# A change to a kernel

A Trainium2 kernel in raw Bass. Each change is traced through the code before it is run; then its result is given, and at the end why.

## The inputs

From the reference program:

~~~python
kernel_name = 'mk_seq_preln_d1_jaxref_r4_f5af25'
~~~

The reference program's inputs, by name, type and shape:

~~~text
L0_attn_x: float32 [4, 1024, 256]
L0_attn_w_qkv: float32 [256, 3072]
L0_attn_w_conv: float32 [16, 1, 13, 1]
L0_attn_w_fc: float32 [1024, 256]
L0_attn_b_fc: float32 [256]
L0_ffn_router_w: float32 [8, 256]
L0_ffn_w_gate: float32 [8, 512, 256]
L0_ffn_w_up: float32 [8, 512, 256]
L0_ffn_w_down: float32 [8, 256, 512]
~~~

## The kernel

This version passes the check below. Parts that the changes do not touch are left out, as marked.

~~~python
import math
from contextlib import ExitStack
import concourse.bass as bass
from concourse import mybir
F32 = mybir.dt.float32
I32 = mybir.dt.int32
U32 = mybir.dt.uint32
ALU = mybir.AluOpType
ACT = mybir.ActivationFunctionType
AX = mybir.AxisListType.X
P = 128
B, N, D = 4, 1024, 256
H, DH, M = 16, 64, 64
INNER = H * DH
J = H // 2
KD = D // P
RT = N // P
ITERS = 6
# ... lines 19 to 24 left out
NQ = B * J
# ... lines 26 to 45 left out
RINGT = 512
# ... lines 47 to 49 left out
NP2 = NQ // 2
# ... lines 51 to 72 left out
KIND = ["early"] * NEARLY + ["unit"] + (["unit"] * 3 + ["quad", "tile"]) * NX + ["unit"] * (NU - 3 * NX - 1) + ["tile"] * (NT - NX)
ITEMS = [2] * (EBLK // 2) + [1] * (EBLK % 2) + [2 if kind == "unit" else 1 for kind in KIND[NEARLY:]]
ORDER = [KIND[:a].count(kind) for a, kind in enumerate(KIND)]
STEP_OF = [(a, h) for a, n in enumerate(ITEMS) for h in range(n)]
NSTEP = len(STEP_OF)
BLOCK = [sum(ITEMS[:a]) for a in range(len(ITEMS) + 1)]
FIRST = NEARLY
# ... lines 80 to 82 left out
PLACED = [i + 5 for i in DONE[:LATE]] + [QT + 1, QT + 4, QT + 5]
def groups_at(steps, i):
    return [g for g, at_ in enumerate(steps) if at_ == i]
def route_bank(g):
    return (6, 1, 5, 5)[max(0, g - LATE + 1)]
def route_at(g):
    return 0 if g == NG - 1 else 256
def down_bank(a, b):
# ... lines 91 to 98 stand in the diff
    return sum(Q - 1 if KIND[i] == "quad" else 1 for i in range(FIRST, a + 1))
def y_before(i):
    return sum(y_step(m) < i for m in range(MT))
def cvt_count(q):
    return q + 1 + sum(CT * b + RINGT // TO <= q for b in range(B))
def sent_before(g, u, v):
    return sum(HOME[h][0] == u and 0 <= v - HOME[h][1] < GROUPS[h][1] for h in range(g))
class Chain:
# ... lines 107 to 122 left out
def layer(nc, x, w_qkv, wq_t, wk_t, conv_band, w_fc, b_fc, router_t, w_gu, w_down, out):
    with ExitStack() as ctx:
        def sb(name, words):
            return ctx.enter_context(nc.sbuf_tensor(name, [P, words], F32))
# ... lines 127 to 130 left out
        xnt_d = dram("xnt_d", (B, P, KD * PADN))
        xs_d = dram("xs_d", (ZROW + P, ROW))
        mem = sb("mem", 50500)
        def at(start, words):
            return mem[:, start:start + words]
        SQ = NQ * P
        HQ = NQ * M
# ... lines 138 to 145 stand in the diff
                for a in (9 * SQ, 4 * SQ, 4 * SQ + KD * PADN, 4 * SQ + 2 * KD * PADN)]
        xm_at = 4 * SQ + 3 * KD * PADN
        xm = at(xm_at, KD * B * M).rearrange("p (k c) -> p k c", k=KD)
        lead_at = xm_at + KD * B * M
        stats = at(lead_at, B * RT * 6).rearrange("p (b t c) -> p b t c", b=B, t=RT)
        mv = at(lead_at + B * RT * 6, B * RT * 2).rearrange("p (b t c) -> p b t c", b=B, t=RT)
        ve, rs, nb, tmp = (at(lead_at + B * RT * (8 + i), B * RT).rearrange("p (b t) -> p b t", b=B) for i in range(4))
        assert lead_at + B * RT * 12 <= 6 * SQ
        pmx = at(xm_at, 2 * 2 * P).rearrange("p (t c) -> p t c", t=2)
        psum = at(xm_at + 2 * 2 * P, 2 * 2 * P).rearrange("p (t c) -> p t c", t=2)
        sums = at(xm_at + 4 * 2 * P, 2 * 2 * P).rearrange("p (u c) -> p u c", u=2)
        assert xm_at + 6 * 2 * P <= 6 * SQ
# ... lines 158 to 163 stand in the diff
        o = 9 * SQ
        o += KD * PADN
        wqt = at(o, J * D).rearrange("p (j c) -> p j c", j=J); o += J * D
        wkt = at(o, J * D).rearrange("p (j c) -> p j c", j=J)
        wk_at = o
        o += J * D
        wv = at(o, KD * INNER).rearrange("p (k c) -> p k c", k=KD)
        o += KD * INNER
        wfc = at(o, J * D).rearrange("p (j c) -> p j c", j=J)
        e3s = [at(a, RT * 2 * P).rearrange("p (t c) -> p t c", t=RT) for a in (o, SQ, wk_at, o + J * D)]
        ro = o + J * D + 2 * INNER
# ... lines 175 to 179 left out
            return at(ro - words, words).rearrange(f"p ({' '.join(names)}) -> p {' '.join(names)}",
                                                   **dict(zip(names[1:], dims[1:])))
        ab, t1, t2, hot, pos = (routing(G, E) for _ in range(5))
        gap, gap_exp, one_hot, cnt, both = (routing(2, G, E) for _ in range(5))
        top = routing(2, G)
        first_e = routing(G)[:, :]
        weight, slot = routing(2, G), routing(2, G)
# ... lines 187 to 193 stand in the diff
        xbs = [at(a, RT * D).rearrange("p (t c) -> p t c", t=RT) for a in (0, HQ, 9 * SQ + KD * PADN + 3 * J * D,
                                                                            9 * SQ + KD * PADN + 4 * J * D)]
        wqk = at(SQ, KD * 2 * INNER).rearrange("p (k c) -> p k c", k=KD)
        w_gu_s = at(0, E * KD * 2 * F).rearrange("p (e k g f) -> p e k g f", e=E, k=KD, g=2)
        pm = at(2 * SQ, NQ * D).rearrange("p (b j c) -> p b j c", b=B, j=J)
        g1 = at(4 * SQ, B * KD * INNER).rearrange("p (b k h c) -> p b k h c", b=B, k=KD, h=H)
        g1c = at(4 * SQ, B * KD * INNER).rearrange("p (b k c) -> p b k c", b=B, k=KD)
        cvt = at(6 * SQ, J * RINGT).rearrange("p (j c) -> p j c", j=J)
        xd = at(7 * SQ, 2 * G * 2 * ROW).rearrange("p (u v c w) -> p u v c w", u=2, v=G, c=2)
        band = at(7 * SQ + 2 * G * 2 * ROW, H * TO).rearrange("p (h c) -> p h c", h=H)
        xr = at(8 * SQ + HQ, XR * D).rearrange("p (u c) -> p u c", u=XR)
        x1t = at(8 * SQ + HQ + XR * D, G * KD * P).rearrange("p (v k c) -> p v k c", v=G, k=KD)
        assert HQ + XR * D + G * KD * P <= SQ
        bfc = sb("bfc", D)[:, :]
        logits = sb("logits", G * E).rearrange("p (v e) -> p v e", v=G)
        lgt = sb("lgt", P)[:, :]
        rwide = sb("rwide", KD * 4 * E)
# ... lines 211 to 213 left out
        xnt2 = [at(9 * SQ + (KD * PADN + J * D) * u, KD * PADN).rearrange("p (k n) -> p k n", k=KD) for u in range(2)]
        x1_at = 9 * SQ + 2 * KD * PADN + J * D
        x1 = at(x1_at, X1 * D).rearrange("p (u c) -> p u c", u=X1)
        assert x1_at + X1 * D <= 9 * SQ + KD * PADN + 4 * J * D + J * D
# ... lines 218 to 222 left out
        ys = at(o, YRING * D).rearrange("p (u c) -> p u c", u=YRING); o += J * D
        xst = at(o, 4 * KD * P).rearrange("p (u k c) -> p u k c", u=2, k=KD); o += 4 * KD * P
        sil = at(o, 2 * F).rearrange("p (u c) -> p u c", u=2)
        xs_e = at(x1_at + X1 * D, EBLK * ROW).rearrange("p (u c) -> p u c", u=EBLK)
        assert XRING * ROW <= 2 * G * 2 * ROW and x1_at + X1 * D + EBLK * ROW <= 9 * SQ + KD * PADN + 4 * J * D
        hid = ex[:, 0].rearrange("p (u c) -> p u c", u=2)
        hidt = ex[:, 1, 0:F].rearrange("p (f c) -> p f c", f=4)
        w_d_c = at(7 * SQ + 2 * G * 2 * ROW, (Q - 1) * 4 * D).rearrange("p (q f c) -> p q f c", q=Q - 1, f=4)
        assert 2 * G * 2 * ROW + (Q - 1) * 4 * D <= 2 * SQ
        wgu_x = [at(a, KD * 2 * F).rearrange("p (k g f) -> p k g f", k=KD, g=2) for a in (9 * SQ, x1_at)]
# ... lines 233 to 239 stand in the diff
        validf = sb("validf", 4)
        rw = sb("rw", KD * E)
        small = sb("small", 512)
        mx = small[:, 96:128]
        sm = small[:, 128:160]
        ri = small[:, 160:192]
        zz = small[:, 192:200]
# ... lines 247 to 252 left out
        idx = sb("idx", 2 * G * 2).rearrange("p (u v c) -> p u v c", u=2, v=G)
# ... lines 254 to 257 left out
        before = small[:, 248:312].rearrange("p (e f) -> p e f", e=E)
        mx2, sm2s, ri2 = (small[:, 288 + 32 * i:320 + 32 * i] for i in range(3))
        assert TAB * E <= 256
        t_tau, u_eid, u_row, t_eid, t_row, c_eid, c_row = (sb(f"tab{i}", TAB) for i in range(7))
        early = sb("early", 2)
        n_pad = sb("n_pad", E)
        half_to = sb("half_to", 8).rearrange("p (u q) -> p u q", u=4)
        tokid = sb("tokid", G * 2).rearrange("p (v c) -> p v c", v=G)
        run = sb("run", E)
        pad = sb("pad", ROW)
        ps = ctx.enter_context(nc.psum_tensor("ps", [P, 8 * 512], F32))
        def bank(i, n=1):
            return ps[:, i * 512:(i + n) * 512]
        S = {}
        def s(name):
            if name not in S:
                S[name] = sem(name)
            return S[name]
        def wait_alone(eng, name, count):
            eng.wait_ge(s(name), count)
            eng.sem_inc(s("passed"), 1)
# ... lines 279 to 286 left out
        def _(sp):
            for b in range(B):
                for hf in range(2):
                    ts = slice(RT // 2 * hf, RT // 2 * (hf + 1))
# ... lines 291 to 294 left out
            sp.dma_start(wqt, wq_t.rearrange("(j p) c -> p j c", p=P)).then_inc(s("w_in"), 16)
            sp.dma_start(rw[:, :].rearrange("p (k e) -> p k e", k=KD),
                         router_t.rearrange("(k p) e -> p k e", p=P)).then_inc(s("w_in"), 16)
# ... lines 298 to 312 left out
            def first_rows():
                sp.wait_ge(s("c2_sim"), 3 * CT)
                sp.wait_ge(s("d_early"), 1)
                e = sp.value_load(early[0:1, 0:1].bitcast(I32), min_val=0, max_val=E - 1)
                sp.dma_start(wgu_e, w_gu[bass.ds(e, 1)].rearrange("o k p g f -> p (o k) g f")).then_inc(s("e_w_in"), 16)
                for u in range(2):
                    for v in range(G):
                        sp.wait_ge(s(f"d_sc{u}{v}"), 32 * sent_before(EARLY + 1, u, v))
                r = sp.value_load(early[0:1, 1:2].bitcast(I32), min_val=0, max_val=(E - 1) * REGION)
                sp.dma_start(xs_e, xs_d[bass.ds(r, EROWS), :].rearrange("(u p) c -> p u c", p=P)).then_inc(s("e_xs_in"), 16)
            sp.wait_ge(s("c1_ut"), NP2 - 3)
            sp.dma_start(wfc, w_fc.rearrange("(j p) c -> p j c", p=P)).then_inc(s("w_in"), 16)
            sp.wait_ge(s("c1_sim"), 2 * NP2)
            sp.dma_start(band, conv_band.rearrange("h p c -> p h c")).then_inc(s("band_in"), 16)
            sp.dma_start(bfc, b_fc.rearrange("(o c) -> o c", o=1).to_broadcast([P, D])).then_inc(s("bfc_in"), 16)
# ... lines 328 to 334 stand in the diff
            for i in range(QT + 4):
                m = y_tile(i - 1)
                if m is not None:
                    store_rows(m)
                    if m + XR < MT:
                        residual_rows(m + XR)
                    if m % 8 == 7:
# ... lines 342 to 350 left out
                if i == PLACED[EARLY] + 2:
                    first_rows()
# ... lines 353 to 362 left out
            def item_rows(a):
# ... lines 364 to 373 left out
                if KIND[a] == "quad":
# ... lines 375 to 389 left out
        def _(pool):
# ... lines 391 to 395 left out
            ch.link(pool.affine_select(out=sums16, in_=sums16, compare_op=ALU.is_ge, fill=0.0,
                                       base=0, pattern=[[-(N // M), RT]], channel_multiplier=1))
            ch.link(pool.affine_select(out=sums16, in_=sums16, compare_op=ALU.is_ge, fill=0.0,
                                       base=N // M - 1, pattern=[[N // M, RT]], channel_multiplier=-1))
            for halo in xnts:
                ch.link(pool.memset(halo[:, :, 0:HALO], 0.0))
                ch.link(pool.memset(halo[:, :, HALO + N:PADN], 0.0))
# ... lines 403 to 409 stand in the diff
            ch.link(pool.affine_select(out=tri[:, :], in_=ones[:, :], compare_op=ALU.is_gt, fill=0.0,
                                       base=0, pattern=[[1, P]], channel_multiplier=-1))
            ch.link(pool.affine_select(out=validf[:, 0:1], in_=validf[:, 0:1], compare_op=ALU.is_ge, fill=0.0,
                                       base=-HALO, pattern=[[0, 1]], channel_multiplier=1))
            ch.link(pool.affine_select(out=validf[:, 1:2], in_=validf[:, 1:2], compare_op=ALU.is_ge, fill=0.0,
                                       base=LAST + HALO - 1, pattern=[[0, 1]], channel_multiplier=-1))
            ch.link(pool.memset(shift[:, :], 0.0))
# ... lines 417 to 440 left out
            for n in range(4 * ITERS):
                gs = slice(8 * (n % 4), 8 * (n % 4) + 8)
                if n < 4:
                    pool.wait_ge(s("i_y0"), n + 1)
                else:
                    pool.wait_ge(s("i_yu"), n - 3)
                pool.tensor_tensor(less[:, gs], y_of[:, gs], eye_shift.unsqueeze(1).to_broadcast([P, 8, M]), ALU.subtract)\
                    .then_inc(s("i_less"), 1)
# ... lines 449 to 453 left out
            pool.tensor_tensor(band, band, shift[:, :].unsqueeze(1).to_broadcast([P, H, TO]), ALU.add)\
                .then_inc(s("band_ok"), 1)
            pool.wait_ge(s("bfc_in"), 16)
            def weigh(q):
# ... lines 458 to 461 left out
                pool.tensor_tensor(a1[:, u], ex[:, u].rearrange("p (h c) -> p h c", h=H),
                                   ri[:, 16 * u:16 * u + 16].unsqueeze(2).to_broadcast([P, H, M]),
# ... lines 464 to 499 left out
            for a in range(FIRST, len(ITEMS)):
                for r in range(BLOCK[a - 1] if a > FIRST else 0, BLOCK[a]):
                    pool.wait_ge(s(f"m_sc{r % YRING}"), 16 * stores(r))
                for r in range(BLOCK[a], BLOCK[a + 1]):
                    wait_alone(pool, "m_y", r + 1)
                    rows = xs[:, (r - EBLK) % XRING]
                    if KIND[a] == "quad":
# ... lines 507 to 512 left out
        def _(act):
            act.wait_ge(s("a_consts"), 1)
            act.activation(zz[:, 6:7], ident[:, 0:1], ACT.Identity, bias=ident[:, 1:2], scale=ident[:, 2:3])
            def normalise(b):
                act.wait_ge(s("a_rs"), b + 1)
                for t in ACT_ROWS[b]:
                    act.activation(xna[:, b, t], xbs[b][:, t], ACT.Identity, bias=nb[:, b, t:t + 1], scale=rs[:, b, t:t + 1])\
                       .then_inc(s("a_xn_act"), 1)
            def columns_out(b):
                for n, ts in enumerate(CHUNKS):
# ... lines 523 to 525 left out
                    for k in range(KD):
                        c = 6 * b + 2 * n + k
                        act.wait_ge(s("a_tp"), c + 1)
                        product = bank(c % 8)[:, 0:len(ts) * (P + RT)].rearrange("p (t c) -> p t c", t=len(ts))
                        at_ = HALO + P * ts[0]
                        act.activation(xnts[b][:, k, at_:at_ + P * len(ts)].rearrange("p (t c) -> p t c", t=len(ts)),
                                       product[:, :, 0:P], ACT.Copy).then_inc(s("a_xnt"), 1)
                        lm = M * b + RT * ts[0]
                        act.activation(xm[:, k, lm:lm + RT * len(ts)].rearrange("p (t c) -> p t c", t=len(ts)),
                                       product[:, :, P:P + RT], ACT.Copy).then_inc(s("a_xnt"), 1)
# ... lines 536 to 541 left out
            for j in range(J):
                act.wait_ge(s("b_lm"), 2 * j + 1)
                act.activation(q_p[:, j], bank(2 * j % 8)[:, 0:B * M], ACT.Copy, scale=DH ** -0.5 / (N // M))\
                   .then_inc(s("b_q"), 1)
            for n in range(2 * KD * 2):
                k, j = n // 4, 2 * (n % 4)
                act.wait_ge(s("c1_g3mm"), n + 1)
                for i in range(2):
                    act.activation(g3[:, :, k, 2 * (j + i)], bank(2 * (n % 4))[:, 256 * i:256 * i + 256].rearrange("p (b c) -> p b c", b=B),
                                   ACT.Copy).then_inc(s("c1_g3a"), 1)
            def c1_raw(p):
# ... lines 553 to 556 left out
                act.activation(e3s[m % 4][:, 4 * h:4 * h + 4], bank(2 * h, 2).rearrange("p (t c) -> p t c", t=4), ACT.Copy)\
# ... lines 558 to 561 left out
            def c1_tokens_out(m):
# ... lines 563 to 565 left out
                act.activation(utb, bank(6).rearrange("p (k c) -> p k c", k=KD), ACT.Copy).then_inc(s("c1_utb"), 1)
            def sim2_exp(b):
                act.wait_ge(s("b_sub"), b + 1)
                act.activation(sm2[:, J * b:J * b + J], sm2[:, J * b:J * b + J], ACT.Exp).then_inc(s("b_exp"), 1)
            def first_values(g):
                act.wait_ge(s("b_scale"), 1)
                act.wait_ge(s("i_y0mm"), g + 1)
                act.activation(y_of[:, 8 * g:8 * g + 8], bank(g).rearrange("p (q c) -> p q c", q=8), ACT.Identity,
# ... lines 574 to 588 stand in the diff
            sim2_exp(0)
            sim2_exp(1)
            c1_raw(3)
            c1_raw(4)
            c1_exp(0)
            c1_raw(5)
            c1_exp(1)
            for m in range(1, NP2):
                c1_tokens_out(m - 1)
                if m + 1 < NP2:
                    c1_exp(m + 1)
                if m + 2 < NP2:
# ... lines 601 to 603 left out
                    sim2_exp(3)
                if m + 2 < NP2:
                    c1_raw(2 * m + 5)
                if m == NP2 - 2:
                    for g in range(4):
                        first_values(g)
            for g in range(3):
                first_rows(g)
# ... lines 612 to 626 stand in the diff
                act.wait_ge(s("c2_g1mm"), n + 1)
                for i in range(2):
# ... lines 629 to 640 stand in the diff
                act.wait_ge(s("c2_rs"), g + 1)
                if sent_before(g, u, v):
                    act.wait_ge(s(f"d_sc{u}{v}"), 32 * sent_before(g, u, v))
                act.activation(xd[:, u, v, :, 0:D], x1[:, m % X1].unsqueeze(1).to_broadcast([P, 2, D]), ACT.Identity,
                               bias=nbg[:, u, v:v + 1], scale=rsg[:, u, v:v + 1]).then_inc(s("c2_norm"), 1)
            def norm_columns(g, h):
                act.wait_ge(s("c2_tp"), PAIRS[g] + h + 1)
                if g >= 1:
                    act.wait_ge(s("c2_lgmm"), LOGITS[g])
                act.activation(x1t[:, 2 * h:2 * h + 2], bank(7).rearrange("p (v k c) -> p v k c", v=2, k=KD), ACT.Copy)\
                   .then_inc(s("c2_x1t"), 1)
            def conv_out(q):
# ... lines 653 to 658 left out
                first = min(rows, RINGT - at_)
                product = bank(4, 2).rearrange("p (j c) -> p j c", j=J)
                act.activation(cvt[:, :, at_:at_ + first], product[:, :, 0:first], ACT.Copy).then_inc(s("c2_cvt"), 1)
                if first < rows:
                    act.activation(cvt[:, :, 0:rows - first], product[:, :, first:rows], ACT.Copy).then_inc(s("c2_cvt"), 1)
# ... lines 664 to 666 left out
            def gap_exponentials(g):
                n = GROUPS[g][1]
                act.wait_ge(s("d_hot"), g + 1)
                act.activation(gap_exp[:, :, 0:n], gap[:, :, 0:n], ACT.Exp, scale=-1.0).then_inc(s("d_exp"), 1)
            def rows_transposed(a):
# ... lines 672 to 675 left out
                act.activation(xst[:, a % 2, :, 0:n * P], bank(7)[:, 0:KD * n * P].rearrange("p (k c) -> p k c", k=KD), ACT.Copy)\
# ... lines 677 to 682 left out
            def later_down_weights(a):
                if ORDER[a] == 0:
                    act.wait_ge(s("d_rest"), 2)
                for q in range(1, Q):
                    e = act.value_load(c_eid[0:1, Q * ORDER[a] + q:Q * ORDER[a] + q + 1].bitcast(I32), min_val=0, max_val=E - 1)
                    if q == 1 and ORDER[a] >= 1:
                        act.wait_ge(s("m_down"), BLOCK[max(b for b in range(a) if KIND[b] == "quad") + 1])
                    act.activation(w_d_c[:, q - 1], w_d_s[:, e], ACT.Copy).then_inc(s("m_quad"), 1)
            def inner_columns(n):
                a = STEP_OF[n][0]
                act.wait_ge(s("m_ht"), ORDER[a] + 1)
                if ORDER[a] >= 1:
                    act.wait_ge(s("m_down"), BLOCK[max(b for b in range(a) if KIND[b] == "quad") + 1])
                act.activation(hidt, bank(5).rearrange("p (f c) -> p f c", f=4), ACT.Copy).then_inc(s("m_quad"), 1)
# ... lines 697 to 727 left out
            for n in range(BLOCK[FIRST], NSTEP):
                gate_out(n)
                a, h = STEP_OF[n]
                if KIND[STEP_OF[n - 1][0]] == "quad":
# ... lines 732 to 734 left out
                if KIND[a] == "quad":
                    later_down_weights(a)
        @block.vector
        def _(dve):
# ... lines 739 to 751 left out
            def normalise(b):
                dve.wait_ge(s("a_rs"), b + 1)
                for t in range(RT):
                    if t not in ACT_ROWS[b]:
                        dve.tensor_scalar(xna[:, b, t], xbs[b][:, t], mv[:, b, t, 0:1], rs[:, b, t:t + 1],
                                          ALU.subtract, ALU.mult).then_inc(s("a_xn_dve"), 1)
# ... lines 758 to 763 left out
            for k in range(KD):
                c = 6 * B - KD + k
                dve.wait_ge(s("a_tp"), c + 1)
                product = bank(c % 8)[:, 0:len(ts) * (P + RT)].rearrange("p (t c) -> p t c", t=len(ts))
                at_ = HALO + P * ts[0]
                dve.tensor_copy(xnts[B - 1][:, k, at_:at_ + P * len(ts)].rearrange("p (t c) -> p t c", t=len(ts)),
                                product[:, :, 0:P]).then_inc(s("a_xnt_dve"), 1)
                lm = M * (B - 1) + RT * ts[0]
                dve.tensor_copy(xm[:, k, lm:lm + RT * len(ts)].rearrange("p (t c) -> p t c", t=len(ts)),
                                product[:, :, P:P + RT]).then_inc(s("a_xnt_dve"), 1)
            for j in range(J):
# ... lines 775 to 797 left out
            def c1_less_max(m):
                e3 = e3s[m % 4]
                dve.wait_ge(s("c1_bc"), m + 1)
                dve.tensor_tensor(e3, e3, bank(5)[:, 0:2 * P].unsqueeze(1).to_broadcast([P, RT, 2 * P]), ALU.subtract)\
# ... lines 802 to 816 left out
            def c1_values(m):
# ... lines 818 to 820 left out
                for i in range(2):
                    n = 2 * m + i
                    dve.tensor_scalar(v3[:, n], bank(7)[:, i * M:(i + 1) * M], r3[:, u + i:u + i + 1], None, ALU.mult)\
                       .then_inc(s("c1_v3"), 1)
            def sim2_less_max(b):
                sl = slice(J * b, J * b + J)
                dve.wait_ge(s("b_sim2"), b + 1)
                pg = bank(6 + b % 2).rearrange("p (q c) -> p q c", q=J)
                ch.link(dve.tensor_reduce(mx2[:, sl], pg, AX, ALU.max))
                dve.tensor_tensor(sm2[:, sl], pg, mx2[:, sl].unsqueeze(2).to_broadcast([P, J, M]), ALU.subtract)\
                   .then_inc(s("b_sub"), 1)
            def sim2_weigh(b):
                sl = slice(J * b, J * b + J)
# ... lines 834 to 836 left out
                dve.tensor_tensor(zt[:, sl], sm2[:, sl], ri2[:, sl].unsqueeze(2).to_broadcast([P, J, M]),
# ... lines 838 to 855 left out
            for m in range(1, NP2):
                if m + 1 < NP2:
# ... lines 858 to 861 left out
                if m + 2 < NP2:
                    c1_first_max(m + 2)
                if m == 4:
                    dve.wait_ge(s("b_cols"), 1)
                    dve.tensor_reduce(zz[:, 1:2], bank(7)[:, 0:NQ], AX, ALU.max).then_inc(s("b_sums"), 1)
                c1_inverse_sums(m - 1)
                c1_values(m - 1)
                if m + 2 < NP2:
# ... lines 870 to 874 left out
                if m + 1 < NP2:
                    c1_sums(m + 1)
                if m == 4:
                    dve.wait_ge(s("b_a"), B)
                    ch.link(dve.tensor_reduce(mx2, zt, AX, ALU.add))
                    dve.tensor_reduce(zz[:, 0:1], mx2, AX, ALU.max).then_inc(s("b_sums"), 1)
                if m == 9:
                    dve.wait_ge(s("b_gmax"), 1)
                    ch.link(dve.tensor_tensor(zz[:, 0:1], zz[:, 2:3], zz[:, 3:4], ALU.mult))
# ... lines 884 to 909 stand in the diff
                for i in range(2):
# ... lines 911 to 924 stand in the diff
            ch.link(dve.tensor_copy(run[:, :], ebase))
            def rows_out(m):
                u = m % X1
                dve.wait_ge(s("c2_y"), m + 1)
                dve.wait_ge(s("c2_xrb"), m + 1)
                if m >= X1:
                    dve.wait_ge(s(f"x1_out{u}"), 16 * (m // X1))
# ... lines 932 to 951 left out
            ch.link(dve.tensor_copy(rwx, rw[:, :].rearrange("p (k e) -> p k e", k=KD).unsqueeze(2).to_broadcast([P, KD, 4, E])))
# ... lines 953 to 969 left out
            def choices(g):
                n = GROUPS[g][1]
                ec = lambda a: a.unsqueeze(1).to_broadcast([P, n, E])
                bc = lambda a: a.unsqueeze(2).to_broadcast([P, n, E])
# ... lines 974 to 978 left out
                for c in range(2):
# ... lines 980 to 984 left out
                    ch.link(dve.tensor_tensor(gap[:, c, 0:n], bc(top[:, c, 0:n]), lg, ALU.subtract))
# ... lines 986 to 990 left out
            def slots(g):
# ... lines 992 to 994 left out
                ch.link(dve.tensor_tensor(t, ab[:, 0:n].unsqueeze(1).to_broadcast([P, 2, n, E]),
                                          top[:, :, 0:n].unsqueeze(3).to_broadcast([P, 2, n, E]), ALU.max))
# ... lines 997 to 1011 left out
                ch.link(dve.tensor_tensor(t, one_hot[:, :, 0:n], pos[:, 0:n].unsqueeze(1).to_broadcast([P, 2, n, E]), ALU.mult))
# ... lines 1013 to 1015 left out
            def less_max(q):
# ... lines 1017 to 1022 left out
                dve.tensor_tensor(ex[:, u].rearrange("p (h c) -> p h c", h=H), sc,
                                  m.unsqueeze(2).to_broadcast([P, H, M]), ALU.subtract).then_inc(s("c2_sub"), 1)
# ... lines 1025 to 1037 left out
            def choose_early():
                ch.link(dve.tensor_tensor(n_e, run[:, :], ebase, ALU.subtract))
# ... lines 1040 to 1047 left out
            def sizes():
                dve.wait_ge(s("d_early"), 1)
                ch.link(dve.tensor_tensor(n_e, run[:, :], ebase, ALU.subtract))
# ... lines 1051 to 1053 left out
            tbc = lambda a: a.unsqueeze(2).to_broadcast([P, TAB, E])
            tec = lambda a: a.unsqueeze(1).to_broadcast([P, TAB, E])
            def whole_items(up, shift):
# ... lines 1057 to 1059 left out
                ch.link(dve.tensor_tensor(before, upto, nt.unsqueeze(1).to_broadcast([P, E, E]), ALU.mult))
                ch.link(dve.tensor_reduce(ends, before, AX, ALU.add))
                ch.link(dve.tensor_tensor(te, ends, nt, ALU.subtract))
            def table(rows, eid, row, done):
                ch.link(dve.scalar_tensor_tensor(out=tc, in0=te, scalar=-float(rows), in1=base, op0=ALU.mult, op1=ALU.add))
                ch.step(dve.memset(delta[:, E - 1:E], 2.0 * ZROW))
                ch.step(dve.tensor_tensor(delta[:, 0:E - 1], tc[:, 1:E], tc[:, 0:E - 1], ALU.subtract))
# ... lines 1067 to 1073 left out
                dve.tensor_scalar(row[:, :].bitcast(I32), row[:, :], tc[:, 0:1], float(ZROW), ALU.add, ALU.min)\
                   .then_inc(s(done), 1)
# ... lines 1076 to 1086 left out
            def rows_weighed(a):
                dve.wait_ge(s("m_down"), BLOCK[a + 1])
                for r in range(BLOCK[a], BLOCK[a + 1]):
# ... lines 1090 to 1092 left out
                    if KIND[a] == "quad":
                        ch.link(dve.tensor_tensor(half_to[:, ORDER[a] % 4].bitcast(I32),
                                                  rows[:, D + 1:D + 2].bitcast(I32).to_broadcast([P, 2]),
# ... lines 1096 to 1098 left out
            def expert_weights(a):
                w, i = a - FIRST, ORDER[a]
                if KIND[a] == "quad":
                    if i == 0:
                        dve.wait_ge(s("d_rest"), 2)
                    to = [wgu[:, w % 2]] + wgu_x
                    sources = [c_eid[0:1, Q * i + q:Q * i + q + 1] for q in range(1, Q)]
                else:
                    to = [wgu[:, w % 2]]
                    sources = [(u_eid if KIND[a] == "unit" else t_eid)[0:1, i:i + 1]]
                for v, source in zip(to, sources):
# ... lines 1110 to 1158 left out
            for n in range(BLOCK[FIRST], NSTEP):
                a, h = STEP_OF[n]
                if h == 0 and KIND[a - 1] != "quad":
                    rows_weighed(a - 1)
                hidden_out(n)
                if h == 0 and KIND[a - 1] == "quad":
# ... lines 1165 to 1177 left out
        def _(pe):
            pe.wait_ge(s("a_consts"), 1)
            idt = ident
            halves = (slice(0, M), slice(M, P))
            for b in range(B):
                for n, ts in enumerate(CHUNKS):
# ... lines 1184 to 1186 left out
                    for k in range(KD):
# ... lines 1188 to 1190 left out
                        for i, t in enumerate(ts):
# ... lines 1192 to 1197 left out
            for j in range(J):
# ... lines 1199 to 1207 left out
            for n in range(2 * KD * 2):
# ... lines 1209 to 1215 left out
                for i in range(2):
                    for h, r in enumerate(halves):
# ... lines 1218 to 1220 left out
            def c1_sim(p, rows_of=None):
                m, h = p // 2, p % 2
                b, j = 2 * m // J, 2 * m % J
# ... lines 1224 to 1242 left out
            def c1_max_rows(m):
# ... lines 1244 to 1246 left out
                for u in range(2):
                    c = 2 * (m % 2) + u
                    mm = pe.transpose(bank(5)[:, u * P:(u + 1) * P], mx[:, c:c + 1].to_broadcast([P, P]), idt)
# ... lines 1250 to 1257 left out
            def c1_ut(m, k):
                b = 2 * m // J
# ... lines 1260 to 1268 left out
            def c1_v3(m):
                if m == 0:
                    pe.wait_ge(s("w_v_in"), 16)
                pe.wait_ge(s("c1_utb"), m + 1)
                if m >= 1:
                    pe.wait_ge(s("c1_v3"), 2 * m)
                for u in range(2):
                    j = (2 * m + u) % J
                    for k in range(KD):
                        for h, r in enumerate(halves):
                            mm = pe.matmul(bank(7)[r, u * M:(u + 1) * M], utb[:, k, u * P + h * M:u * P + (h + 1) * M],
                                           wv[:, k, j * P + h * M:j * P + (h + 1) * M], start=(k == 0), stop=(k == KD - 1))
                mm.then_inc(s("c1_v3mm"), 1)
            def sim2(b):
                for j in range(J):
                    for r in halves:
# ... lines 1285 to 1287 left out
            def column_sums():
                pe.wait_ge(s("b_a"), B)
                for q in range(NQ):
                    for r in halves:
                        mm = pe.matmul(bank(7)[r, q:q + 1], zt[r, q], ones[r, 0:1], start=True, stop=True)
                mm.then_inc(s("b_cols"), 1)
            def first_square(g):
                for i in range(8):
                    for r in halves:
                        mm = pe.matmul(bank(g)[r, i * M:(i + 1) * M], zt[r, 8 * g + i], zt[r, 8 * g + i], start=True, stop=True)
                mm.then_inc(s("i_y0mm"), 1)
            def first_rows(g):
# ... lines 1300 to 1309 stand in the diff
            def first(n):
# ... lines 1311 to 1341 stand in the diff
                pe.wait_ge(s("c1_g3b"), 2 * (5 + p))
                c1_sim(p)
            pe.wait_ge(s("c1_g3a"), 4 * KD * 2)
            pe.wait_ge(s("c1_g3b"), 4 * KD * 2)
            sim2(0)
            sim2(1)
            c1_sim(2)
# ... lines 1349 to 1359 left out
            for m in range(1, NP2):
                more, last = m + 2 < NP2, m >= NP2 - 2
                if m + 1 < NP2 and m != 2:
# ... lines 1363 to 1367 left out
                if m in (2, 4):
                    pe.wait_ge(s("c1_v3"), 2 * m - 2)
# ... lines 1370 to 1380 left out
                if m == NP2 - 2:
                    pe.wait_ge(s("c1_raw"), 2 * NP2)
                    for g in range(4):
                        first_square(g)
                if m == NP2 - 1:
                    pe.wait_ge(s("i_y0"), 4)
                    for g in range(3):
                        first_rows(g)
                if m != NP2 - 2:
                    c1_sum_columns(m - 1)
                    c1_v3(m - 1)
                c1_ut(m, 0)
                if more and m > 1:
                    c1_max_columns(m + 2)
                if m == NP2 - 2:
                    c1_sum_columns(m - 1)
                    c1_v3(m - 1)
                if m == NP2 - 1:
# ... lines 1399 to 1440 stand in the diff
                    pe.wait_ge(s("c2_g1a"), 2 * n)
                    pe.wait_ge(s("c2_g1b"), 2 * n)
                for i in range(2):
                    for h, r in enumerate(halves):
# ... lines 1445 to 1470 stand in the diff
                b, t, u = q // CT, q % CT, q % 2
                if t == 0 and b >= 1:
                    pe.wait_ge(s(f"c2_xnt_in{b % 2}"), 16 * ((b + 1) // 2))
                if q >= 2:
                    pe.wait_ge(s("c2_sub"), q - 1)
                for half in range(2):
                    for k in range(KD):
# ... lines 1478 to 1520 left out
            def c2_y(m):
                b, at_ = m // (N // P), P * m % RINGT
                pe.wait_ge(s("c2_cvt"), cvt_count(y_step(m) - 3))
                for j in range(J):
                    mm = pe.matmul(bank(6)[:, 0:D], cvt[:, j, at_:at_ + P], pm[:, b, j], start=(j == 0), stop=(j == J - 1))
# ... lines 1526 to 1533 left out
            def c2_counts(g):
                n = GROUPS[g][1]
                pe.wait_ge(s("d_hot"), g + 1)
                for r, rows_of in enumerate((tri, ones)):
# ... lines 1538 to 1541 left out
            def token_step(i):
                if i == 1:
                    pe.wait_ge(s("p_pm"), NQ // 4)
# ... lines 1545 to 1586 left out
            def hidden(c, n):
                a, h = STEP_OF[n]
                if KIND[a] == "quad":
# ... lines 1590 to 1634 left out
            def down(n):
                (a, h), u = STEP_OF[n], n % 2
                if KIND[a] != "quad":
# ... lines 1638 to 1646 left out
                if KIND[a] == "quad":
# ... lines 1648 to 1694 left out
            first = BLOCK[FIRST]
            for n in range(first, NSTEP):
                a, h = STEP_OF[n]
                hidden(0, n)
                after_quad = KIND[STEP_OF[n - 1][0]] == "quad"
# ... lines 1700 to 1743 left out
~~~

## The check

Each version is built for the chip and then run in the instruction-level simulator with its race detector on. The run must end, and the outputs must be finite and agree with the reference within bounds. A version can fail by a data race, a semaphore race, a deadlock, NaN or inf, wrong values, a read of memory that it has not written, or a refusal by the build. The simulator fills memory that was never written with NaN and refuses most reads of bytes that still belong to an earlier tile.

## Change 1, to the kernel above

~~~diff
--- before.py
+++ after.py
@@ -91,8 +91,8 @@
     return 4 + 2 * (b if ITEMS[a] == 2 else a % 2)
 def stores(r):
     return sum(2 if KIND[STEP_OF[n][0]] == "quad" else 1 for n in range(r % YRING, r + 1, YRING))
-def last_bank(n):
-    return 2 if n == 4 * ITERS - 1 else 4 + 2 * (n % 2)
+def value_bank(g):
+    return (4, 6, 0, 2)[g]
 def loads(a):
     return sum(Q if KIND[i] == "quad" else 1 for i in range(FIRST + (a - FIRST) % 8, a + 1, 8))
 def copies(a):
@@ -138,8 +138,8 @@
         zt = at(0, HQ).rearrange("p (q c) -> p q c", q=NQ)
         yu = at(SQ, 2 * HQ).rearrange("p (q c) -> p q c", q=NQ)
         y_of, u_of = yu[:, :, 0:M], yu[:, :, M:2 * M]
-        mw = at(2 * SQ, 2 * 16 * M).rearrange("p (u q c) -> p u q c", u=2, q=8)
-        quad = at(2 * SQ + HQ, 2 * 8 * M).rearrange("p (u q c) -> p u q c", u=2, q=8)
+        tw = at(2 * SQ, 4 * 16 * M).rearrange("p (u q c) -> p u q c", u=4, q=8)
+        quad = at(3 * SQ + HQ, 4 * 8 * M).rearrange("p (u q c) -> p u q c", u=4, q=8)
         less = at(3 * SQ, HQ).rearrange("p (q c) -> p q c", q=NQ)
         xna = at(2 * SQ, B * RT * D).rearrange("p (b t c) -> p b t c", b=B, t=RT)
         xnts = [at(a, KD * PADN).rearrange("p (k n) -> p k n", k=KD)
@@ -158,6 +158,7 @@
         q_p = at(6 * SQ, HQ).rearrange("p (j c) -> p j c", j=J)
         k_p = at(6 * SQ + HQ, HQ).rearrange("p (j c) -> p j c", j=J)
         v3 = at(6 * SQ, HQ).rearrange("p (q c) -> p q c", q=NQ)
+        wts = at(6 * SQ, HQ).rearrange("p (q c) -> p q c", q=NQ)
         g3 = at(7 * SQ, B * KD * INNER).rearrange("p (b k h c) -> p b k h c", b=B, k=KD, h=H)
         g3c = at(7 * SQ, B * KD * INNER).rearrange("p (b k c) -> p b k c", b=B, k=KD)
         sm2 = at(SQ + HQ, HQ).rearrange("p (q c) -> p q c", q=NQ)
@@ -187,7 +188,6 @@
         assert ro <= 50496
         o += J * D
         ex = at(o, 2 * INNER).rearrange("p (u c) -> p u c", u=2); o += 2 * INNER
-        wts = at(o, 8 * M).rearrange("p (u s c) -> p u s c", u=2, s=4)
         utb = at(o, KD * 2 * P).rearrange("p (k c) -> p k c", k=KD)
         o += RT * P + KD * P
         assert o <= 50500
@@ -233,7 +233,7 @@
         ids = sb("ids", P + RT)
         ident, sums16 = ids[:, 0:P], ids[:, P:P + RT]
         eyes = sb("eyes", 3 * M)
-        eye1, eye_shift, eye_quad = (eyes[:, i * M:(i + 1) * M] for i in range(3))
+        eye1, eye_shift, eye_last = (eyes[:, i * M:(i + 1) * M] for i in range(3))
         tri = sb("tri", P)
         ones = sb("ones", P)
         shift = sb("shift", TO)
@@ -328,7 +328,7 @@
             for m in range(XR):
                 residual_rows(m)
             sp.wait_ge(s("a_xnt_out"), 16 * (B - 1))
-            sp.wait_ge(s("p_wt_mm"), NQ // 4)
+            sp.wait_ge(s("p_wt_mm"), 4)
             for e in range(4):
                 expert_gate_up(e)
             batch_columns(1)
@@ -403,7 +403,7 @@
             ch.sync()
             pool.sem_inc(s("a_consts"), 1)
             ch.link(pool.tensor_tensor(eye1, ident[:, 0:M], ident[:, M:P], ALU.add))
-            for eye, c in ((eye_shift, 3.5), (eye_quad, 2.75)):
+            for eye, c in ((eye_shift, 15.0 / 7), (eye_last, 3.25)):
                 ch.link(pool.tensor_scalar(eye, eye1, c, 0.0, ALU.mult, ALU.add))
             ch.link(pool.memset(ones[:, :], 1.0))
             ch.link(pool.memset(validf[:, :], 1.0))
@@ -574,15 +574,15 @@
                                scale=zz[:, 1:2]).then_inc(s("i_y0"), 1)
             def first_rows(g):
                 act.wait_ge(s("i_u0mm"), g + 1)
-                act.activation(u_of[:, 8 * g:8 * g + 8], bank(g).rearrange("p (q c) -> p q c", q=8), ACT.Identity,
+                act.activation(u_of[:, 8 * g:8 * g + 8], bank(g if g < 3 else 6).rearrange("p (q c) -> p q c", q=8), ACT.Identity,
                                scale=zz[:, 1:2]).then_inc(s("i_u0"), 1)
             def products_out(n):
-                act.wait_ge(s("i_first"), n + 1)
-                if n >= 2:
-                    act.wait_ge(s("i_second"), n - 1)
+                act.wait_ge(s("i_quad"), n + 1)
+                if n >= 4:
+                    act.wait_ge(s("i_second"), n - 3)
+                c = 0 if n < 4 * (ITERS - 1) else M
                 product = bank(2 * (n % 2), 2).rearrange("p (q c) -> p q c", q=8)
-                for c in (0, M):
-                    act.activation(mw[:, n % 2, :, c:c + M], product[:, :, c:c + M], ACT.Copy, scale=0.25).then_inc(s("i_mw"), 1)
+                act.activation(tw[:, n % 4, :, c:2 * M], product[:, :, c:2 * M], ACT.Copy, scale=0.25).then_inc(s("i_tw"), 1)
             c1_raw(0)
             c1_raw(1)
             c1_raw(2)
@@ -612,15 +612,13 @@
             products_out(0)
             products_out(1)
             c1_tokens_out(NP2 - 1)
-            products_out(2)
             first_rows(3)
-            for n in range(3, 4 * ITERS):
+            for n in range(2, 4 * ITERS - 1):
                 products_out(n)
             def values_out(g):
                 act.wait_ge(s("p_wt_mm"), g + 1)
-                if g >= 2:
-                    act.wait_ge(s("p_mm"), g - 1)
-                act.activation(wts[:, g % 2], bank(g % 2)[:, 0:4 * M].rearrange("p (s c) -> p s c", s=4), ACT.Copy)\
+                product = bank(value_bank(g), 2).rearrange("p (o c) -> p o c", o=2)[:, :, 0:4 * M]
+                act.activation(wts[:, 8 * g:8 * g + 8].rearrange("p (o q) c -> p o (q c)", o=2), product, ACT.Copy)\
                    .then_inc(s("p_wt"), 1)
             def g1_even_heads(n):
                 k, j = n // 4, 2 * (n % 4)
@@ -629,12 +627,13 @@
                     act.activation(g1[:, :, k, 2 * (j + i)], bank(6)[:, 256 * i:256 * i + 256].rearrange("p (b c) -> p b c", b=B),
                                    ACT.Copy, scale=DH ** -0.5).then_inc(s("c2_g1a"), 1)
             act.wait_ge(s("a_xnt_out"), 16 * (B - 1))
+            values_out(0)
+            products_out(4 * ITERS - 1)
+            values_out(1)
+            values_out(2)
             g1_even_heads(0)
-            values_out(0)
-            values_out(1)
+            values_out(3)
             for g in range(1, NQ // 4):
-                if g < NQ // 4 - 1:
-                    values_out(g + 1)
                 g1_even_heads(g)
             def norm_rows(g, v):
                 m, (u, v) = GROUPS[g][0] + v, (HOME[g][0], HOME[g][1] + v)
@@ -884,26 +883,24 @@
                     dve.reciprocal(zz[:, 1:2], zz[:, 0:1]).then_inc(s("b_scale"), 1)
             c1_inverse_sums(NP2 - 1)
             def quadratic(n):
-                dve.wait_ge(s("i_mw"), 2 * n + 1)
-                if n >= 2:
-                    dve.wait_ge(s("i_second"), n - 1)
-                dve.scalar_tensor_tensor(out=quad[:, n % 2], in0=mw[:, n % 2, :, 0:M], scalar=4.0,
-                                         in1=eye_quad.unsqueeze(1).to_broadcast([P, 8, M]),
-                                         op0=ALU.mult, op1=ALU.add).then_inc(s("i_quad"), 1)
+                dve.wait_ge(s("i_first"), n + 1)
+                dve.wait_ge(s("i_less"), n + 1)
+                square = bank(2 * (n % 2), 2).rearrange("p (q c) -> p q c", q=8)[:, :, 0:M]
+                dve.scalar_tensor_tensor(out=quad[:, n % 4], in0=less[:, 8 * (n % 4):8 * (n % 4) + 8], scalar=7.0, in1=square,
+                                         op0=ALU.mult, op1=ALU.subtract).then_inc(s("i_quad"), 1)
             def next_values(n):
-                gs = slice(8 * (n % 4), 8 * (n % 4) + 8)
                 dve.wait_ge(s("i_second"), n + 1)
-                c = 0 if n < 4 * (ITERS - 1) else M
-                to, product = yu[:, gs, c:2 * M], bank(last_bank(n), 2).rearrange("p (q c) -> p q c", q=8)[:, :, c:2 * M]
-                dve.scalar_tensor_tensor(out=to, in0=to, scalar=27.0 / 32, in1=product, op0=ALU.mult, op1=ALU.subtract)\
+                to = yu[:, 8 * (n % 4):8 * (n % 4) + 8]
+                product = bank(4 + 2 * (n % 2), 2).rearrange("p (q c) -> p q c", q=8)
+                dve.scalar_tensor_tensor(out=to, in0=to, scalar=13.0 / 4, in1=product, op0=ALU.mult, op1=ALU.add)\
                    .then_inc(s("i_yu"), 1)
             quadratic(0)
             quadratic(1)
             c1_values(NP2 - 1)
-            next_values(0)
             for n in range(2, 4 * ITERS):
                 quadratic(n)
-                next_values(n - 1)
+                if n - 2 < 4 * (ITERS - 1):
+                    next_values(n - 2)
             def g1_odd_heads(n):
                 k, j = n // 4, 2 * (n % 4)
                 dve.wait_ge(s("c2_g1mm"), n + 1)
@@ -911,14 +908,15 @@
                     dve.tensor_scalar(g1[:, :, k, 2 * (j + i) + 1], bank(7)[:, 256 * i:256 * i + 256].rearrange("p (b c) -> p b c", b=B),
                                       DH ** -0.5, None, ALU.mult).then_inc(s("c2_g1b"), 1)
             dve.wait_ge(s("a_xnt_out"), 16 * (B - 1))
-            g1_odd_heads(0)
-            next_values(4 * ITERS - 1)
-            for g in range(NQ // 4):
-                if g >= 1:
-                    g1_odd_heads(g)
+            def products_kept(g):
                 dve.wait_ge(s("p_mm"), g + 1)
                 dve.tensor_copy(pm[:, g // 2, 4 * (g % 2):4 * (g % 2) + 4].rearrange("p (s o) c -> p o s c", o=2),
                                 bank(4 - 2 * (g % 2), 2).rearrange("p (o s c) -> p o s c", o=2, s=2)).then_inc(s("p_pm"), 1)
+            products_kept(0)
+            g1_odd_heads(0)
+            for g in range(1, NQ // 4):
+                g1_odd_heads(g)
+                products_kept(g)
             for v in (ecol, ebase, t_tau[:, :]):
                 ch.step(dve.tensor_copy(v, v.bitcast(I32)))
             ch.sync()
@@ -1300,10 +1298,9 @@
                 pe.wait_ge(s("c1_v3"), 8 * g + 8)
                 for i in range(8):
                     for r in halves:
-                        mm = pe.matmul(bank(g)[r, i * M:(i + 1) * M], zt[r, 8 * g + i], v3[r, 8 * g + i], start=True, stop=True)
+                        mm = pe.matmul(bank(g if g < 3 else 6)[r, i * M:(i + 1) * M], zt[r, 8 * g + i], v3[r, 8 * g + i],
+                                       start=True, stop=True)
                 mm.then_inc(s("i_u0mm"), 1)
-            def first_ready(n):
-                pe.wait_ge(s("i_less"), n + 1)
             spread = [i // 2 + 4 * (i % 2) for i in range(8)]
             def crossed(h, i):
                 return halves[(h + i // 4) % 2]
@@ -1311,31 +1308,34 @@
                 for i in spread:
                     q = 8 * (n % 4) + i
                     for h in range(2):
-                        mm = pe.matmul(bank(2 * (n % 2), 2)[crossed(h, i), i * 2 * M:(i + 1) * 2 * M], less[halves[h], q],
+                        mm = pe.matmul(bank(2 * (n % 2), 2)[crossed(h, i), i * 2 * M:(i + 1) * 2 * M], y_of[halves[h], q],
                                        yu[halves[h], q], start=True, stop=True)
                 mm.then_inc(s("i_first"), 1)
             def second(n):
                 for i in spread:
                     for h in range(2):
-                        mm = pe.matmul(bank(4 + 2 * (n % 2), 2)[crossed(h, i), i * 2 * M:(i + 1) * 2 * M], quad[halves[h], n % 2, i],
-                                       mw[halves[h], n % 2, i], start=True, stop=True)
+                        mm = pe.matmul(bank(4 + 2 * (n % 2), 2)[crossed(h, i), i * 2 * M:(i + 1) * 2 * M], quad[halves[h], n % 4, i],
+                                       tw[halves[h], n % 4, i], start=True, stop=True)
                 mm.then_inc(s("i_second"), 1)
-            def last_second(n):
-                pe.wait_ge(s("i_mw"), 2 * n + 2)
-                pe.wait_ge(s("i_quad"), n + 1)
-                pe.wait_ge(s("i_yu"), n - 1)
+            def turn(n, done):
+                wait_alone(pe, "i_yu", done + n - 1)
+                wait_alone(pe, "i_tw", done + n + 1)
+                first(n + 2)
+                second(n)
+            def value_place(g, h, i):
+                return bank(value_bank(g) + i // 4)[halves[h], i % 4 * M:(i % 4 + 1) * M]
+            def last_rows(g):
+                for i in range(8):
+                    for h, r in enumerate(halves):
+                        mm = pe.matmul(value_place(g, h, i), u_of[r, 8 * g + i], eye_last[r], start=True, stop=False)
+                mm.then_inc(s("i_rows"), 1)
+            def last_second(g):
+                pe.wait_ge(s("i_rows"), g + 1)
                 for i in spread:
                     for h in range(2):
-                        mm = pe.matmul(bank(last_bank(n), 2)[crossed(h, i), (2 * i + 1) * M:(2 * i + 2) * M], quad[halves[h], n % 2, i],
-                                       mw[halves[h], n % 2, i, M:2 * M], start=True, stop=True)
-                mm.then_inc(s("i_second"), 1)
-            def turn(n, done):
-                wait_alone(pe, "i_less", done + n + 2)
-                first(n + 1)
-                wait_alone(pe, "i_mw", 2 * done + 2 * n + 2)
-                wait_alone(pe, "i_quad", done + n + 1)
-                wait_alone(pe, "i_yu", done + n - 1)
-                second(n)
+                        r = crossed(h, i)
+                        mm = pe.matmul(value_place(g, h, i), tw[r, g, i, M:2 * M], quad[r, g, i], start=False, stop=True)
+                mm.then_inc(s("p_wt_mm"), 1)
             pe.wait_ge(s("consts"), 1)
             for p in range(2):
                 pe.wait_ge(s("c1_g3a"), 2 * (5 + p))
@@ -1399,42 +1399,25 @@
                     c1_sum_columns(m)
                     for n in range(2):
                         pe.wait_ge(s("i_u0"), n + 2)
-                        first_ready(n)
                         first(n)
                 c1_ut(m, 1)
                 if m == 1:
                     c1_max_columns(m + 2)
+            c1_v3(NP2 - 1)
+            pe.wait_ge(s("i_tw"), 1)
+            first(2)
+            first_rows(3)
             pe.wait_ge(s("c1_r3"), NP2)
-            pe.wait_ge(s("i_mw"), 2)
-            pe.wait_ge(s("i_quad"), 1)
             second(0)
-            c1_v3(NP2 - 1)
-            first_ready(2)
-            first(2)
-            pe.wait_ge(s("i_mw"), 4)
-            first_rows(3)
-            pe.wait_ge(s("i_quad"), 2)
+            pe.wait_ge(s("i_u0"), 4)
+            pe.wait_ge(s("i_tw"), 2)
+            first(3)
             second(1)
-            pe.wait_ge(s("i_u0"), 4)
             turn(2, 0)
             turn(3, 0)
             with pe.Fori(0, ITERS - 2) as it:
                 for n in range(4, 8):
                     turn(n, 4 * it)
-            for n in range(4 * (ITERS - 1), 4 * ITERS - 1):
-                first_ready(n + 1)
-                first(n + 1)
-                last_second(n)
-            pe.wait_ge(s("w_in"), 16 * 3)
-            def landmark_values(g):
-                pe.wait_ge(s("i_yu"), 4 * (ITERS - 1) + g // 2 + 1)
-                if g >= 2:
-                    pe.wait_ge(s("p_wt"), g - 1)
-                for i in range(4):
-                    q = 4 * g + i
-                    for r in halves:
-                        mm = pe.matmul(bank(g % 2)[r, i * M:(i + 1) * M], u_of[r, q], eye1[r], start=True, stop=True)
-                mm.then_inc(s("p_wt_mm"), 1)
             def g1_round(n):
                 k, j = n // 4, 2 * (n % 4)
                 if n >= 1:
@@ -1445,26 +1428,40 @@
                         mm = pe.matmul(bank(6 + h)[:, 256 * i:256 * i + 256], wqt[r, j + i, k * P:(k + 1) * P],
                                        k_p[r, j + i], start=True, stop=True)
                 mm.then_inc(s("c2_g1mm"), 1)
-            pe.wait_ge(s("i_yu"), 4 * ITERS - 2)
-            g1_round(0)
-            landmark_values(0)
-            last_second(4 * ITERS - 1)
-            for g in range(NQ // 4):
-                if g < NQ // 4 - 1:
-                    landmark_values(g + 1)
-                if g >= 1:
-                    g1_round(g)
-                pe.wait_ge(s("p_wt"), g + 1)
-                if g < 2:
-                    pe.wait_ge(s("i_yu"), 4 * ITERS - 1 + g)
+            def value_product(g):
+                pe.wait_ge(s("p_wt"), 4 if g == 1 else g // 2 + 1)
                 if g >= 2:
                     pe.wait_ge(s("p_pm"), g - 1)
                 for i in range(4):
                     q = 4 * g + i
                     to = bank(4 - 2 * (g % 2) + i % 2)[:, i // 2 * D:(i // 2 + 1) * D]
                     for h, r in enumerate(halves):
-                        mm = pe.matmul(to[halves[(h + i) % 2]], wts[r, g % 2, i], wfc[r, q % J], start=True, stop=True)
+                        mm = pe.matmul(to[halves[(h + i) % 2]], wts[r, q], wfc[r, q % J], start=True, stop=True)
                 mm.then_inc(s("p_mm"), 1)
+            LAST_TURN = 4 * (ITERS - 1)
+            pe.wait_ge(s("i_yu"), LAST_TURN - 1)
+            last_rows(0)
+            pe.wait_ge(s("i_tw"), LAST_TURN + 1)
+            first(LAST_TURN + 2)
+            last_second(0)
+            pe.wait_ge(s("i_yu"), LAST_TURN)
+            last_rows(1)
+            pe.wait_ge(s("i_tw"), LAST_TURN + 2)
+            first(LAST_TURN + 3)
+            last_second(1)
+            pe.wait_ge(s("i_tw"), LAST_TURN + 3)
+            last_rows(2)
+            pe.wait_ge(s("w_in"), 16 * 3)
+            value_product(0)
+            last_second(2)
+            pe.wait_ge(s("i_tw"), LAST_TURN + 4)
+            last_rows(3)
+            pe.wait_ge(s("p_wt"), 2)
+            g1_round(0)
+            last_second(3)
+            for g in range(1, NQ // 4):
+                g1_round(g)
+                value_product(g)
             pe.wait_ge(s("c2_g1a"), NQ // 2)
             pe.wait_ge(s("c2_g1b"), NQ // 2)
             def c2_sim(q):
~~~

### Trace

1. Hunks in order.
   - `last_bank` goes; `value_bank(g)` gives banks (4, 6, 0, 2), each used with its neighbour.
   - `mw` (2 slots) becomes `tw` (4 slots of 1024 words at 2*SQ); `quad` gets 4 slots at 3*SQ+HQ.
   - `wts` moves to 6*SQ, HQ words, over `v3`.
   - `eye_quad` becomes `eye_last` (3.25); `eye_shift` becomes 15/7.
   - SP waits `p_wt_mm` >= 4.
   - ACT: row set 3 uses bank 6; `products_out` waits `i_quad`, fills `tw` and raises `i_tw`; `values_out` copies two banks.
   - DVE: `quad` = 7*less - square; `next_values` = 13/4*to + product, only for n < 20; `products_kept` is split out.
   - PE: `first` multiplies `y_of` by `yu`; `turn` is reordered; `last_rows` and `last_second` accumulate in PSUM; `value_product` reads the new `wts`.

2. Space. B=4 and J=8 give NQ=32, SQ=4096, HQ=2048. `tw` is 4*16*64 = 4096 words, 2*SQ to 3*SQ. `less` is 3*SQ to 3*SQ+2048, and `quad`, 4*8*64 = 2048 words, ends at 4*SQ. The three are disjoint. `pm` lies on the same span from 2*SQ. `products_kept(0)` writes the first 1024 words, `tw` slot 0, after `p_mm` >= 1. PE issues `value_product(0)` after `last_second(0)`, the last reader of that slot, and matmuls complete in program order. Group 1 writes slot 1, and its `value_product` follows `last_second(3)`. These overlaps are ordered.

3. `wts` over `v3`. The last printed reader of `v3` is `first_rows(3)` on PE. `values_out(0)` waits `p_wt_mm` >= 1, raised by `last_second(0)`, much later on PE. `k_p` starts at 6*SQ+HQ, just beyond `wts`, so `g1_round` keeps its operand.

4. Iteration algebra. `less` = Y - (15/7)I, so `quad` = 7Y - 15I - Y². `tw` = [Y², YU]/4. The update is (13Y - 15Y² + 7Y³ - Y⁴)/4, a coherent polynomial; U gets the same factor. `first` no longer needs `less`, and `quadratic` takes over `i_less` n+1.

5. Semaphores of a middle trip, n=4: `turn` waits `i_yu` >= 3 (next_values 0 to 2) and `i_tw` >= 5. `first(6)` writes banks 0-1, last read by `quadratic(4)` and `products_out(4)`; the latter waits `i_quad` >= 5, so `i_tw` >= 5 covers both. `second(4)` writes banks 4-5, last read by `next_values(2)`, covered by `i_yu` >= 3. `quadratic(8)` reuses slot 0 after `next_values(5)` on DVE's FIFO, which waited `i_second` >= 6, past `second(4)`. ACT waits `i_second` >= n-3 for `tw`. Pool's last trip, n=23, waits `i_yu` >= 20, and `next_values` runs 20 times. Can anything starve? `first(22)` needs `i_yu` 19 and `i_tw` 21, both supplied without the later turn; no cycle appears.

6. Start and tail banks. `second(1)` uses banks 6-7 after `i_u0` >= 4, by which time row set 3 has left bank 6, and `first_rows(3)` waited `c1_v3` >= 32. `last_rows(0)` takes banks 4-5 after `i_yu` >= 19, `last_rows(1)` 6-7 after 20, `last_rows(2)` 0-1 after `i_tw` >= 23, `last_rows(3)` 2-3 after 24. `value_product(0)` rewrites 4-5 after `p_wt` >= 1. `g1_round(0)` rewrites 6-7 after `p_wt` >= 2. `value_product(1)` rewrites 2-3 after `p_wt` >= 4. ACT's order `values_out(0)`, `products_out(23)`, `values_out(1)`, `values_out(2)` matches PE's order without a cycle.

7. Which partitions hold which head in `quad`? `first` writes `bank(...)[crossed(h, i), ...]` with `halves[(h + i // 4) % 2]`. For i=4, head 0's square therefore lies on partitions 64-127. `less[:, gs]` is `y_of[:, gs]` minus the eye, on the head's own half. `y_of` is uncrossed: `first_square` writes `[r, ...]`, and `second` reads crossed `tw` and crosses its output back. So for i=4..7, `7*less - square` subtracts one head's square from the other head's `less`. The former kernel made `quad` from `mw` and an identity alone, where crossing was harmless. This puts a wrong polynomial in half of the pairs. Its size depends on how alike the two heads are; with 3.25-fold growth per turn in weak directions, a small mismatch may grow.

8. Accumulation in the tail. `last_rows(g)` issues, for i=0..7, `start=True, stop=False` at `value_place(g, h, i)`: bank `value_bank(g) + i // 4`, columns 64*(i%4) onward, rows `halves[h]`. Then `last_second(g)` adds with `start=False`.
   - For g=0, bank 4, partitions 0-63: i=0 clears the bits and sets columns 0-63; i=1 starts again; i=2 and i=3 likewise.
   - The Trainium skill's PSUM page says the first-matmul flag clears written bits over the whole 2 KiB bank on the quadrants written, leaving the data. After i=3 only columns 192-255 have their bits set.
   - `last_second(0)` then writes i=0 at columns 0-63 with the bit clear, so it overwrites; the 3.25*U part is lost. The same befalls i=1 and i=2, and i=4, 5, 6 in bank 5. Only i=3 and i=7 add.
   - Could `spread` order (0, 4, 1, 5, 2, 6, 3, 7) rescue it? No; no start happens between, and each column range is written once per half.

9. Does another line repair it? `values_out(g)` copies columns 0 to 255 of both banks straight to `wts`, and `value_product` uses them. Nothing adds U again, since `next_values` stops at n < 20. The product alone, quad*tw, is finite, so by the PSUM page's account of the chip six pairs of every eight carry finite but wrong values into `pm` and so into the attention output. No memory is unwritten here, since an overwrite is a valid write. The operand forms are legal: SBUF for matmul inputs, and one PSUM input for the DVE operation.

10. Weighing. Waits and overlaps traced come out ordered. Two value faults remain: the head mix in `quad` for i >= 4, and the lost 3.25*U term from repeated starts in one bank. The second holds on every schedule and drops a leading term for three quarters of the pairs. The forecast is a run that ends with finite outputs beyond the bounds; growth to inf through the head mix is possible but less likely.

Verdict before the run: it gives wrong values (chance of passing: 6 in 100).

### Result

The version failed with a data race.

~~~text
RaceCondition: Single-core race (core 0)
READ(mem) without proper synchronization with prior op WRITE(mem) which is DVE instruction #373, but this READ is only synchronized with DVE instructions through #368.
Prior Instruction I-4573 : DVE TensorScalarPtr wait:S[i_less]>=1 out=[dt.float32@mem_set+14336:[[50500, 128], [1, 512]]] in=[dt.float32@mem_set+12288:[[50500, 128], [1, 512]], 7, dt.float32@ps_set:[[4096, 128], [128, 8], [1, 64]]] op0=AluOpType.mult reverse0=False op1=AluOpType.subtract reverse1=False apply_transpose=False is_tensor_scalar_addr=False is_scalar_tensor_tensor=True is_tensor_tensor_scan=False negate_second_output=False  update:S[i_quad]++1
Current Instruction I-8980 :  PE Matmult out=[dt.float32@ps_set+3328:[[4096, 128], [1, 256]]] in=[dt.float32@mem_set+47168:[[50500, 128], [1, 256]], dt.float32@mem_set+14464:[[50500, 128], [1, 128]]] start_tensor_calc=True stop_tensor_calc=False tile_size=(128, 128) tile_position=(0, 0) 
~~~

## Trying a fix

`quadratic(0)` on DVE writes `quad` slot 0 at word 14336 (3*SQ+HQ); PE's matmul reads 14464. `xna` starts at 8192, 2048 words per batch, so 14464 is batch 3, row tile 0, second column block. Moving operand 47168 is `e3s[3]`; output 3328 is bank 6, column 256: `c1_ut(NP2 - 1, 1)`, issued after `first(0)` releases DVE. Moving `quad` over batch 3 caused this; step 2 overlooked `xna`. Batch 3 needs data written only after that call. `tw` slots 2 and 3 qualify: `products_out(2)` follows `first(2)`. Delaying `quadratic` would stall needlessly. Two faults found by the trace go too: step 7, cured by keeping heads uncrossed, since Pool cannot cross `less`; step 8, cured by one start per bank and half.

~~~diff
--- before.py
+++ after.py
@@ -139,7 +139,7 @@
         yu = at(SQ, 2 * HQ).rearrange("p (q c) -> p q c", q=NQ)
         y_of, u_of = yu[:, :, 0:M], yu[:, :, M:2 * M]
-        tw = at(2 * SQ, 4 * 16 * M).rearrange("p (u q c) -> p u q c", u=4, q=8)
-        quad = at(3 * SQ + HQ, 4 * 8 * M).rearrange("p (u q c) -> p u q c", u=4, q=8)
-        less = at(3 * SQ, HQ).rearrange("p (q c) -> p q c", q=NQ)
+        tw = at(3 * SQ, 4 * 16 * M).rearrange("p (u q c) -> p u q c", u=4, q=8)
+        quad = at(2 * SQ + HQ, 4 * 8 * M).rearrange("p (u q c) -> p u q c", u=4, q=8)
+        less = at(2 * SQ, HQ).rearrange("p (q c) -> p q c", q=NQ)
         xna = at(2 * SQ, B * RT * D).rearrange("p (b t c) -> p b t c", b=B, t=RT)
         xnts = [at(a, KD * PADN).rearrange("p (k n) -> p k n", k=KD)
@@ -1304,5 +1304,5 @@
             spread = [i // 2 + 4 * (i % 2) for i in range(8)]
             def crossed(h, i):
-                return halves[(h + i // 4) % 2]
+                return halves[h]
             def first(n):
                 for i in spread:
@@ -1328,5 +1328,5 @@
                 for i in range(8):
                     for h, r in enumerate(halves):
-                        mm = pe.matmul(value_place(g, h, i), u_of[r, 8 * g + i], eye_last[r], start=True, stop=False)
+                        mm = pe.matmul(value_place(g, h, i), u_of[r, 8 * g + i], eye_last[r], start=(i % 4 == 0), stop=False)
                 mm.then_inc(s("i_rows"), 1)
             def last_second(g):
~~~

`less` and `quad` now cover `xna` batches 0 and 1, `tw` batches 2 and 3, still 8192 words. `products_kept(0)` overwrites part of `less`, whose last reader is `quadratic`, and waits for `p_mm` >= 1, which PE raises only after `i_tw` >= 23 and so after `i_quad` >= 23; later groups of `pm` follow `last_second(3)`. Uncrossed heads match in `less`, square, `tw` and output. One start per bank half clears the bits, so later columns overwrite and `last_second` adds. No wait is added. The risks are a left-out user of these words and the accuracy of the new polynomial. Chance of passing: 77 in 100.

The patched version stopped with an error in the simulator.

~~~text
RuntimeError: I-9359: start=False matmul into ps outside an open accumulation group in that PSUM bank (none started, already stopped, or the data belongs to another group): missing start=True?
~~~

### A second try, on top of the first

The run reports the data race no more. The first try's patch fell short for step 8: the simulator refuses a `start=False` matmul outside an open accumulation group. The message names I-9359, but not which call that is. Two places of that try break the rule. In `last_rows`, i=1 to 3 used `start=False` at columns no start had named. In `last_second`, i=0 carries `stop=True`, yet i=1 follows in the same bank with `start=False`. The change splits the sums: four per bank and half opened together, then finished in a later call. Restoring every start would again clear earlier bits. A repair has to finish each sum before the next start in its bank and half, as printed `c1_v3` does. So both matmuls go side by side into `last_second`, and `last_rows` with `i_rows` goes.

~~~diff
--- before.py
+++ after.py
@@ -1325,14 +1325,9 @@
             def value_place(g, h, i):
                 return bank(value_bank(g) + i // 4)[halves[h], i % 4 * M:(i % 4 + 1) * M]
-            def last_rows(g):
-                for i in range(8):
-                    for h, r in enumerate(halves):
-                        mm = pe.matmul(value_place(g, h, i), u_of[r, 8 * g + i], eye_last[r], start=(i % 4 == 0), stop=False)
-                mm.then_inc(s("i_rows"), 1)
             def last_second(g):
-                pe.wait_ge(s("i_rows"), g + 1)
                 for i in spread:
                     for h in range(2):
                         r = crossed(h, i)
+                        pe.matmul(value_place(g, h, i), u_of[r, 8 * g + i], eye_last[r], start=True, stop=False)
                         mm = pe.matmul(value_place(g, h, i), tw[r, g, i, M:2 * M], quad[r, g, i], start=False, stop=True)
                 mm.then_inc(s("p_wt_mm"), 1)
@@ -1441,20 +1436,16 @@
             LAST_TURN = 4 * (ITERS - 1)
             pe.wait_ge(s("i_yu"), LAST_TURN - 1)
-            last_rows(0)
             pe.wait_ge(s("i_tw"), LAST_TURN + 1)
             first(LAST_TURN + 2)
             last_second(0)
             pe.wait_ge(s("i_yu"), LAST_TURN)
-            last_rows(1)
             pe.wait_ge(s("i_tw"), LAST_TURN + 2)
             first(LAST_TURN + 3)
             last_second(1)
             pe.wait_ge(s("i_tw"), LAST_TURN + 3)
-            last_rows(2)
             pe.wait_ge(s("w_in"), 16 * 3)
             value_product(0)
             last_second(2)
             pe.wait_ge(s("i_tw"), LAST_TURN + 4)
-            last_rows(3)
             pe.wait_ge(s("p_wt"), 2)
             g1_round(0)
~~~

Each column range and half now gets `start=True` and at once its `start=False, stop=True` partner, so the group is open when the second matmul adds. A later start clears only the bits of finished sums and leaves their data. All bank waits stay ahead of `last_second`, and `p_wt_mm` still rises on its last matmul. `u_of` is read later, but SP's loads wait for `p_wt_mm` >= 4. What remains is a left-out user of the moved words and the polynomial's accuracy. Chance of passing: 83 in 100.

The patched version passed the check.

The pass bears out the new placement as the cure of the race; no run isolates steps 7 and 8, and none of the runs was made on a chip. The early `last_rows` calls and the crossing are given up. Naming `c1_ut(NP2 - 1, 1)` rested on a body left out: likely. "Pool cannot cross `less`" holds for this elementwise form only. "Two places" and "has to" overreach: by the code, the bank's group was still open after i=0 of `last_rows`, and `stop=True` at i=0 of `last_second` closed it. That makes `last_second` the likelier place, but the message does not settle it.

## Why change 1 failed

Before the change, `quad` stood at 10240 to 11264, in batch 1 of `xna`, and `mw` in batch 0: both were finished with by then. The race is real for a chip: the architecture page calls unsynchronised access by independent engines a hazard, and the matmul could read polynomial values as tokens.

The refused run adds a rule of the simulator, as its message puts it for this kernel's matmuls: a `start=False` matmul needs a group still open in its bank. There `last_second` most likely closed the group at i=0; which call the simulator refused is inferred from the code.

The trace in hindsight. Step 2 fell short. "The three are disjoint." is true of `tw`, `less` and `quad`, but the step compared only those and `pm`, not `xna`, whose line stands as context right after the hunk's edited lines. In effect it treated the normalised rows as dead. Step 10's "Waits and overlaps traced come out ordered" inherits the gap, and it ranked the value faults first.

Steps 7 and 8 hold by the code and the PSUM page, though no run shows their effect alone. The patched version has neither: square and `less` stay on one half, and each start is followed at once by the matmul that adds to it, so no later start comes between. By that page the last-matmul flag has no effect on trn2 and the bits stay set until the next first-matmul flag over them, so the first try's single start per bank and half would have added there too. The second patch therefore answers the simulator's rule about open groups; the race was already gone with the first.

To carry over. When a scratch buffer is moved or enlarged inside one hand-addressed tensor, list every other view over its new words, and find each view's last reader in issue order before the new writer's waits can be met.
